# A change to a kernel

A Trainium2 kernel in raw Bass. Each change is traced through the code before it is run; then its result is given, and at the end why.

## The inputs

From the reference program:

~~~python
kernel_name = 'mk_adj_preln_d2_adj_r2_5f3689'
~~~

The reference program's inputs, by name, type and shape:

~~~text
x: float32 [4096, 128]
adj: float32 [4096, 4096]
L0_gnn_weight: float32 [128, 128]
L0_gnn_bias: float32 [128]
L1_gnn_context: float32 [4096, 256]
L1_gnn_W_common: float32 [128, 256]
L1_gnn_w_left: float32 [128]
L1_gnn_b_left: float32 []
L1_gnn_w_right: float32 [128]
L1_gnn_b_right: float32 []
~~~

## The kernel

This version passes the check below. Parts that the changes do not touch are left out, as marked.

~~~python
# ... lines 1 to 3 stand in the diff
F32 = mybir.dt.float32
F16 = mybir.dt.float16
BF16 = mybir.dt.bfloat16
I8 = mybir.dt.int8
ALU = mybir.AluOpType
ACT = mybir.ActivationFunctionType
AX_X = mybir.AxisListType.X
RMAX = bass.bass_isa.ReduceOp.max
P = 128
Q = 32
NQ = P // Q
L = 4
CH = L * P
XSLOTS = 4
# ... lines 18 to 23 stand in the diff
ARTANH_CLIP = 1.0 - 1e-7
LN_EPS = 1e-5
SLOPE = 0.2
SCALE = 4096.0
class Steps:
    def __init__(self, eng, sem, base=0):
        self.eng, self.sem, self.base, self.n = eng, sem, base, 0
    def __call__(self, ins):
        self.n += 1
        ins.then_inc(self.sem, 1)
        self.eng.wait_ge(self.sem, self.base + self.n)
def bass_two_graph_layers(nc, x, adj, weight, bias, context, w_common, w_left, b_left, w_right, b_right, out):
    N, D = x.shape
    C = context.shape[1]
    NK = N // P
    NC = N // CH
    TH = NC * HALVES
    GW = 2 * D + 2
    assert D == P and NC % 2 == 0 and NC >= 4 and w_common.shape == (P, C)
    with ExitStack() as ctx:
        def sb(name, shape, dt):
            return ctx.enter_context(nc.sbuf_tensor(name, shape, dt))
        def sem(name):
            return ctx.enter_context(nc.semaphore(name))
        mask = sb("mask", [P, NC, NK, CH], I8)
        h2_room = sb("h2_room", [P, NK * D * 4], I8)
        phase_1_bytes = NK * D * 4 + XSLOTS * CH * L * 4 + TSLOTS * CH * 4
        phase_2_bytes = 2 * NK * GW * 2 + 3 * 2 * L * CH * 2
        room = sb("room", [P, max(phase_1_bytes, phase_2_bytes) + CH * 4], I8)
        relu_u = sb("relu_u", [P, L, D], F32)
# ... lines 54 to 67 stand in the diff
            for s in shape:
                n *= s
            v = tensor[:, offset:offset + n * size].bitcast(dt)
            if len(shape) == 2:
                v = v.rearrange("p (a b) -> p a b", a=shape[0])
            if len(shape) == 3:
                v = v.rearrange("p (a b c) -> p a b c", a=shape[0], b=shape[1])
            return v
        o = 0
        xt = view(room, o, [NK, D], F32)
        o += NK * D * 4
        loaded = view(room, o, [XSLOTS, L * NQ, L * Q], F32)
        o += XSLOTS * CH * L * 4
        turned = view(room, o, [TSLOTS, CH], F32)
# ... lines 82 to 100 left out
        neg_part = view(h2_room, o, [2, GW], F32)
        o += 2 * GW * 4
        y = view(h2_room, o, [L, D], F32)
        o += L * D * 4
# ... lines 105 to 138 stand in the diff
        zeroed, ident_made, powers_made = sem("ident_zeroed"), sem("ident_made"), sem("powers_made")
        adj_in = [sem(f"adj_loaded_{s}") for s in range(XSLOTS)]
        block_turned, block_multiplied, half_signed = sem("block_turned"), sem("block_multiplied"), sem("half_signed")
        dve_step, pool_step, weight_heads, weights_summed = (sem("dve_step"), sem("pool_step"), sem("weight_heads"),
# ... lines 143 to 149 stand in the diff
        mx_done, mx_squared, mx_copied = sem("mx_done"), sem("mx_squared"), sem("mx_copied")
        roots_asked, roots_done = sem("roots_asked"), sem("roots_done")
# ... lines 152 to 162 stand in the diff
        shrunk_ready, tanh_ready = sem("shrunk_ready"), sem("tanh_ready")
        xk_loaded, x1_ready, x1_stored = sem("xk_loaded"), sem("x1_ready"), sem("x1_stored")
        var_ready, std_ready, norm2_ready, h2_ready = (sem("var_ready"), sem("std_ready"), sem("norm2_ready"),
# ... lines 166 to 179 left out
        x_l, cx_l = (t.rearrange("(s b l q) d -> l b q s d", b=NQ, l=L, q=Q) for t in (x, context))
# ... lines 181 to 201 left out
        def by_l(t, l, j=None):
            v = t.rearrange("p (s l) d -> p l s d", l=L)[:, l]
            return v if j is None else v[:, j * L:(j + 1) * L]
# ... lines 205 to 207 left out
        groups = [(u // 2, u % 2, [L * s + u // 2 for s in range(L * (u % 2), L * (u % 2) + L)])
                  for u in range(NK // L)]
        NG = len(groups)
        assert NK // L // 2 == L
# ... lines 212 to 221 stand in the diff
                for b in range(NQ):
                    sp.dma_start(os[b], xk[b * Q:(b + 1) * Q]).then_inc(x1_stored, 16)
            def load_x(p):
                if not (isinstance(p, int) and p == 0):
                    sp.wait_ge(x1_stored, p * (16 * NQ))
                    sp.wait_ge(h2_ready, p)
                xs = pick(x_n, p)
                for b in range(NQ):
                    sp.dma_start(xk[b * Q:(b + 1) * Q], xs[b]).then_inc(xk_loaded, 16)
            def load(c, _):
                rows = pick(adj_n, c)
                for g in range(NC):
                    if not (isinstance(c, int) and c == 0 and g < XSLOTS):
                        sp.wait_ge(block_turned, c * NK + L * (g - XSLOTS + 1))
# ... lines 236 to 241 stand in the diff
                        load_x(c - 1)
            chunked(sp, load)
            store_x1(NC - 2)
            load_x(NC - 1)
            def neg_left_row(c, parity):
                sp.dma_start(nl[parity], (nl_dram[c * L:(c + 1) * L] if isinstance(c, int) else
                                          nl_dram[bass.ds(c * L, L)]).rearrange("(a l) p -> a (l p)", a=1)
                             .broadcast_to([P, CH])).then_inc(nl_loaded[parity], 16)
            def rows_out(p):
                os = pick(out_n, p)
                for b in range(NQ):
                    sp.dma_start(x1k[b * Q:(b + 1) * Q], os[b]).then_inc(x1_loaded, 16)
# ... lines 254 to 266 left out
            sp.wait_ge(x1_stored, NC * 16 * NQ)
# ... lines 268 to 273 left out
            rows_out(NC - 2)
            rows_out(NC - 1)
# ... lines 276 to 281 stand in the diff
            pool.wait_ge(zeroed, 1)
            nc.gpsimd.affine_select(out=ident[:], in_=ident[:], compare_op=ALU.not_equal, fill=1.0, base=0,
                                    pattern=[[-1, P]], channel_multiplier=1).then_inc(ident_made, 1)
            pool.dma_start(Wc, w_common).then_inc(context_weights_in, 16)
            for n, w in enumerate((w_left, w_right)):
                pool.dma_start(wlr[:, n:n + 1], w.rearrange("(d a) -> d a", a=1)).then_inc(context_weights_in, 16)
            for n, w in enumerate((b_left, b_right)):
                pool.dma_start(wlr[:, 2 + n:3 + n], w.broadcast_to([P, 1])).then_inc(context_weights_in, 16)
            pool.wait_ge(powers_made, 1)
            inv_root, root = (powers[:, n:n + 1] for n in (0, L))
            def power(dst, src, exponent):
                n = src.shape[1]
                return nc.gpsimd.tensor_tensor(dst, src, exponent.broadcast_to([P, n]), ALU.pow)
            pool.wait_ge(bias_summed, 1)
            power(post[:, 1:2], post[:, 0:1], root)
            power(post[:, 3:4], post[:, 0:1], inv_root).then_inc(bias_powers, 1)
# ... lines 298 to 324 stand in the diff
            pool.wait_ge(weight_cols, 1)
            for g in range(NC):
                ks, place_of = (slice(n * L, n * L + L) for n in (g, (g - 1) % NC))
                scaled, head, rest = h2[:, place_of, :], G[0][:, ks, 0:D], G[0][:, ks, D:2 * D]
# ... lines 329 to 339 left out
            def last_steps(c, parity):
# ... lines 341 to 348 left out
                pool.wait_ge(x1_loaded, c * (16 * NQ) + 16 * NQ)
                nc.gpsimd.tensor_tensor(y, y, x1k, ALU.add).then_inc(y_ready, 1)
            chunked(pool, last_steps)
        @block.tensor
        def _(pe):
            pe.wait_ge(ident_made, 1)
            pe.wait_ge(weights_in, 16 * 3)
            pe.transpose(ps_W[:, 0:P], W_in, ident[:]).then_inc(small_turned, 1)
# ... lines 357 to 367 stand in the diff
                    pe.wait_ge(h_ready, L * (u + 1))
                    if u >= 2:
                        pe.wait_ge(hT_copied, u - 1)
                    for n, k in enumerate(groups[u][2]):
                        mm = pe.transpose(ps_hT[u % 2][:, n * P:(n + 1) * P], h[:, k, :], ident[:])
                    mm.then_inc(hT_turned, 1)
                if u >= 1:
                    t = u - 1
                    pe.wait_ge(hT_copied, t + 1)
                    if t >= 2:
# ... lines 378 to 405 stand in the diff
                    pe.wait_ge(relu_ready, p)
                    pe.wait_ge(u_squared, p)
                for l in range(L):
                    mm = pe.transpose(support[:, l, :], support_T[:, l * P:(l + 1) * P], ident[:])
                mm.then_inc(support_turned, 1)
            def product(c, parity):
                number = isinstance(c, int)
                if not number or c >= 2:
                    pe.wait_ge(support_copied, c - 1)
                for k in range(NK):
                    pe.wait_ge(block_turned, c * NK + k + 1)
                    if number and c == 0:
                        pe.wait_ge(xt_ready, k + 1)
                    pe.matmul(acc[parity], xt[:, k, :], turned[:, k % TSLOTS, :],
# ... lines 420 to 428 stand in the diff
                number = isinstance(c, int)
                for g in range(NC):
                    pe.wait_ge(parts_ready, c * NC + g + 1)
                    for t in range(L):
# ... lines 433 to 439 left out
                        for kk in range(L):
# ... lines 441 to 444 left out
                            for w, part in ((0, neg), (1, pos)):
                                mm = pe.matmul(ps[:, 2 * t + w, 0:GW], part[slot(c, g)][:, kk, t * P:(t + 1) * P],
                                               G[w][:, k, :], start=(k == 0), stop=(k == NK - 1))
                        if g == NC - 1:
                            mm.then_inc(rows_summed, 1)
                        elif t == L - 1:
                            mm.then_inc(parts_used, 1)
            chunked(pe, attend)
        @block.scalar
        def _(act):
# ... lines 455 to 464 stand in the diff
                    act.wait_ge(mx_done, u - 1)
                nc.scalar.activation(hT[:, u % 2, :], ps_hT[u % 2], ACT.Copy).then_inc(hT_copied, 1)
# ... lines 467 to 475 stand in the diff
                    nc.scalar.activation(h[:, k, :], x_in[:, k, :], ACT.Relu, bias=sv[:, 3, k:k + 1],
                                         scale=sv[:, 2, k:k + 1]).then_inc(h_ready, 1)
                if u >= 1:
                    copy_hT(u - 1)
                if u >= 2:
                    copy_mx(u - 2)
# ... lines 482 to 508 stand in the diff
                    act.wait_ge(block_multiplied, p * NK + NK)
                    if not (isinstance(p, int) and p == 0):
                        act.wait_ge(support_turned, p)
                    nc.scalar.activation(support_T[:], acc_of[0], ACT.Copy).then_inc(support_copied, 1)
                def squares():
                    act.wait_ge(relu_ready, p + 1)
                    nc.scalar.activation(sq1, support, ACT.Square).then_inc(u_squared, 1)
                    nc.scalar.activation(sq2, relu_u[:], ACT.Square).then_inc(relu_squared, 1)
                def tanh():
                    act.wait_ge(shrunk_ready, p + 1)
                    nc.scalar.activation(post[:, 28:32], post[:, 24:28], ACT.Tanh).then_inc(tanh_ready, 1)
                def normed():
                    act.wait_ge(norm2_ready, p + 1)
                    if isinstance(p, int) and p == NC - 1:
                        act.wait_ge(rest0_ready, 1)
                    for l in range(L):
                        dst = (h2[:, row + l, :] if isinstance(p, int) else
                               h2[:, bass.ds(row + l, 1), :].rearrange("p o d -> p (o d)"))
                        ins = nc.scalar.activation(dst, xk[:, l, :], ACT.Relu, bias=post[:, 36 + l:37 + l],
                                                   scale=post[:, 48 + l:49 + l])
                    ins.then_inc(h2_ready, 1)
                return {0: copy, 4: squares, 8: tanh, 13: normed}
            acc_of = [None]
            def signs(c, parity):
                number = isinstance(c, int)
# ... lines 534 to 549 stand in the diff
            acc_of[0] = acc[1]
            last = post_steps(NC - 1)
            last[0]()
            last[4]()
            def edges(c, parity):
                number = isinstance(c, int)
                mc = mask[:, c] if number else mask[:, bass.ds(c, 1)].rearrange("p o k i -> p (o k) i")
                for g in range(NC):
                    if number and c == 0:
                        act.wait_ge(h2_ready, g + 1)
                        for k in range(g * L, g * L + L):
                            nc.scalar.activation(G[1][:, k, 0:D], h2[:, k, :], ACT.Copy,
                                                 scale=s1_col[:, k:k + 1]).then_inc(head_ready, 1)
# ... lines 563 to 572 left out
                    nc.scalar.activation(neg[slot(c, g)], mc[:, g * L:(g + 1) * L, :], ACT.Relu,
                                         scale=4.0).then_inc(edges_ready, 1)
# ... lines 575 to 590 left out
            def scale_rows(p):
                for t in range(L):
# ... lines 593 to 595 left out
                    nc.scalar.activation(neg_part[:, t % 2, :], ps[:, 2 * t, 0:GW], ACT.Copy,
                                         scale=cols(b_col, p * L + t, 1)).then_inc(neg_scaled, 1)
# ... lines 598 to 601 left out
        def _(dve):
            v = nc.vector
            step = Steps(dve, dve_step)
            def affine0(l):
                dve.wait_ge(rstd0_ready, l + 1)
                v.scalar_tensor_tensor(out=cols_l(sv[:, 3, :], l), in0=by_l(mv0, l)[:, :, 0], scalar=-1.0,
                                       in1=cols_l(sv[:, 2, :], l), op0=ALU.mult, op1=ALU.mult).then_inc(
                    affine_ready, 1)
            for l in range(L):
                dve.wait_ge(x_in_sem[l], 16 * NQ)
                ks = range(l, NK, L)
# ... lines 613 to 617 left out
                for k in ks:
                    ins = v.bn_aggr(mv0[:, k, :], stats0[:, k, :])
# ... lines 620 to 641 stand in the diff
                    dve.wait_ge(h_squared, u + 1)
                    v.reduce_sum(cols_l(sv[:, 5, :], l, j), by_l(x_in, l, j), AX_X)
                if u >= 2:
                    l, j, ks = groups[u - 2]
# ... lines 646 to 654 stand in the diff
                step(v.tensor_scalar(p, n, cap, None, ALU.min))
                v.tensor_scalar(lo, p, 1.0, None, ALU.add)
                v.tensor_scalar(hi, p, -1.0, 1.0, ALU.mult, ALU.add).then_inc(act_asked, 1)
# ... lines 658 to 663 left out
                dve.wait_ge(act_done, asked)
                step(v.tensor_tensor(lo, lo, hi, ALU.subtract))
                step(v.scalar_tensor_tensor(out=s, in0=lo, scalar=-0.5, in1=s, op0=ALU.mult, op1=ALU.add))
                step(v.tensor_tensor(s, s, m, ALU.mult))
# ... lines 668 to 674 stand in the diff
            step(v.tensor_scalar(P1, sv[:, 11, :], MAX_NORM, None, ALU.min))
            step(v.tensor_tensor(X2, P1, P1, ALU.mult))
            step(v.tensor_tensor(P1, P1, sv[:, 25, :], ALU.mult))
            XY = sv[:, 16, :]
# ... lines 679 to 691 left out
            step(v.tensor_tensor(T2, A, B, ALU.mult))
            step(v.tensor_tensor(T2, T2, MB, ALU.mult))
            step(v.scalar_tensor_tensor(out=T1, in0=T2, scalar=2.0, in1=T1, op0=ALU.mult, op1=ALU.add))
# ... lines 695 to 739 stand in the diff
                chain = Steps(dve, dve_step, p * POST + step.n)
                UI, RN, INV, F, VN, TH_, TF, CO = (post[:, a:b] for a, b in (
                    (8, 12), (12, 16), (16, 20), (20, 24), (24, 28), (28, 32), (32, 36), (56, 60)))
                def relu():
                    dve.wait_ge(support_turned, p + 1)
                    v.tensor_scalar(relu_u[:], support, 0.0, None, ALU.max).then_inc(relu_ready, 1)
                def sums():
                    dve.wait_ge(u_squared, p + 1)
                    v.reduce_sum(post[:, 0:4], sq1, AX_X)
                    dve.wait_ge(relu_squared, p + 1)
                    chain(v.reduce_sum(post[:, 4:8], sq2, AX_X))
                    v.tensor_scalar(post[:, 0:8], post[:, 0:8], MIN_NORM2, None, ALU.max).then_inc(sums_ready, 1)
                def shrink():
                    dve.wait_ge(norms_ready, p + 1)
                    chain(v.tensor_scalar(F, UI, ARTANH_RIM, 1.0, ALU.mult, ALU.min))
                    v.tensor_tensor(VN, F, RN, ALU.mult).then_inc(shrunk_ready, 1)
                def residual():
                    dve.wait_ge(tanh_ready, p + 1)
                    v.reciprocal(INV, VN)
                    chain(v.scalar_tensor_tensor(out=TF, in0=TH_, scalar=MAX_NORM, in1=F, op0=ALU.min, op1=ALU.mult))
                    chain(v.tensor_tensor(CO, TF, INV, ALU.mult))
                    dve.wait_ge(xk_loaded, p * (16 * NQ) + 16 * NQ)
                    for l in range(L):
                        ins = v.scalar_tensor_tensor(out=xk[:, l, :], in0=relu_u[:, l, :], scalar=CO[:, l:l + 1],
                                                     in1=xk[:, l, :], op0=ALU.mult, op1=ALU.add)
                    ins.then_inc(x1_ready, 1)
                def spread():
                    dve.wait_ge(x1_ready, p + 1)
                    for l in range(L):
                        ins = v.bn_stats(stats[:, l, :], xk[:, l, :])
                    chain(ins)
                    v.memset(post[:, 61:62], 0.0)
                    for l in range(L):
                        ins = v.bn_aggr(mv[:, l, :], stats[:, l, :])
                    chain(ins)
                    v.tensor_scalar(post[:, 40:44], mv[:, :, 1], LN_EPS, None, ALU.add).then_inc(var_ready, 1)
                def affine():
                    dve.wait_ge(std_ready, p + 1)
                    if not first:
                        dve.wait_ge(h2_ready, p)
                    v.scalar_tensor_tensor(out=post[:, 36:40], in0=mv[:, :, 0], scalar=-1.0, in1=post[:, 48:52],
                                           op0=ALU.mult, op1=ALU.mult).then_inc(norm2_ready, 1)
                    chain_len[0] = chain.n
                return {6: relu, 10: sums, 14: shrink, 18: residual, 21: spread, 25: affine}
# ... lines 784 to 802 stand in the diff
            last = [f for _, f in sorted(post_steps(NC - 1).items())]
# ... lines 804 to 809 stand in the diff
            dve.wait_ge(weight_heads, 1)
            for w, s_col in ((0, s0_col), (1, s1_col)):
                ins = v.tensor_tensor(G[w][:, :, 2 * D + 1], s_col[:], G[w][:, :, 2 * D], ALU.subtract)
# ... lines 813 to 820 left out
            def split(c, parity):
                number = isinstance(c, int)
# ... lines 823 to 865 left out
def kernel(**inputs):
# ... lines 867 to 871 left out
    arrays, args = {}, []
    for name in _INS:
# ... lines 874 to 877 left out
        args.append(nc.dram_tensor(f"in_{name}_dram", a.shape, _mybir.dt.from_np(a.dtype), kind="ExternalInput").ap())
    for i, (shape, dtype) in enumerate(_OUTS):
        dt = _mybir.dt.from_np(_np.dtype(dtype))
        args.append(nc.dram_tensor(f"out_{i}_dram", shape, dt, kind="ExternalOutput").ap())
# ... lines 882 to 884 left out
~~~

## The check

Each version is built for the chip and then run in the instruction-level simulator with its race detector on. The run must end, and the outputs must be finite and agree with the reference within bounds. A version can fail by a data race, a semaphore race, a deadlock, NaN or inf, wrong values, a read of memory that it has not written, or a refusal by the build. The simulator fills memory that was never written with NaN and refuses most reads of bytes that still belong to an earlier tile. The race detector takes semaphore waits and drains, with what follows from them, as order. Queue order serves between TensorE's matmuls and transposes, except in the row-tile case below; on another engine it does not order a compute instruction's write after an earlier compute instruction's read, whatever the distance. It also counts as data races, when nothing orders them, two engines on one PSUM bank and 32-partition quadrant, reads included; two matmuls from different row tiles of one tiling mode into one bank and quadrant; and two Pool instructions in which different Q7 cores both read or both write the same 16 partitions, the cores being counted from each operand's start partition. A wait on an engine's compute instruction covers its earlier compute instructions. Most reads of SBUF or PSUM bytes last written under another tensor's name are refused, padding included.

## Change 1, to the kernel above

~~~diff
--- before.py
+++ after.py
@@ -1,3 +1,4 @@
+import math
 from contextlib import ExitStack
 import concourse.bass as bass
 from concourse import mybir
@@ -18,6 +19,8 @@
 HB = 2
 HALVES = L // HB
 TSLOTS = 4
+XT_AHEAD = 4
+BESIDE = 8
 MIN_NORM2 = 1e-30
 MAX_NORM = 1.0 - 1e-5
 ARTANH_RIM = 6.103033822758835
@@ -54,14 +57,14 @@
         xk = sb("xk", [P, L, D], F32)
         ident = sb("ident", [P, P], F32)
         r_col = sb("r_col", [P, NK], F32)
-        a_col = sb("a_col", [P, NK], F32)
-        b_col = sb("b_col", [P, NK], F32)
-        s1_col = sb("s1_col", [P, NK], F32)
-        s0_col = sb("s0_col", [P, NK], F32)
+        factors = sb("factors", [P, 4, NK], F32)
+        a_col, b_col, s1_col, s0_col = (factors[:, n, :] for n in range(4))
         post = sb("post", [P, 64], F32)
         stats = sb("stats", [P, L, 6], F32)
         mv = sb("mv", [P, L, 2], F32)
         powers = sb("powers", [P, 2 * L], F32)
+        euler = sb("euler", [P, 1], F32)
+        constants = sb("constants", [P, 3], F32)
         def view(tensor, offset, shape, dt):
             size = {F32: 4, F16: 2, BF16: 2}[dt]
             n = 1
@@ -105,34 +108,31 @@
         x1k = view(h2_room, o, [L, D], F32)
         nl = [nl_even, nl_odd]
         scratch = mask[:, :, :, :].rearrange("p c k i -> p (c k i)")
-        place = [NK * CH]
+        place = [NC * NK * CH]
         for n, slots in enumerate((pos, neg, pos, neg)):
             slots.append(view(scratch, n * L * CH * 2, [L, CH], BF16))
         def tmp(shape):
             n = 4
             for d in shape:
                 n *= d
-            place[0] += n
-            assert place[0] <= NC * NK * CH
-            return view(scratch, place[0] - n, shape, F32)
-        x_in, h, mx, cx = tmp([NK, D]), tmp([NK, D]), tmp([NK, D]), tmp([NK, C])
-        W_in, WT, WTb, b_colv, hb_colv = tmp([D]), tmp([D]), tmp([1]), tmp([1]), tmp([1])
+            place[0] -= n
+            assert place[0] >= NK * CH
+            return view(scratch, place[0], shape, F32)
+        cx, v_rows, w_wide, lr, extreme = tmp([NK, C]), tmp([2, C]), tmp([2, P]), tmp([2, NK]), tmp([NK])
+        neg_l, wlr, Wc = tmp([NK]), tmp([4]), tmp([C])
+        x_in, h, mx = tmp([NK, D]), tmp([NK, D]), tmp([NK, D + 1])
+        W_in, WT, b_colv, hb_colv = tmp([D]), tmp([D + 1]), tmp([1]), tmp([1])
         bias_b, hb, b_sq = tmp([D]), tmp([D]), tmp([D])
-        Wc, wlr, vc = tmp([C]), tmp([4]), tmp([2, 2])
-        hT, cxT, fb = tmp([2, L * P]), tmp([2, L * P]), tmp([2, D])
+        hT, fb = tmp([2, L * P]), tmp([XT_AHEAD, D])
         stats0, mv0 = tmp([NK, 6]), tmp([NK, 2])
-        sv = tmp([26, NK])
-        nlT, l_col = tmp([P]), tmp([NK])
+        sv, table_cells = tmp([26, NK]), tmp([5])
+        products = x_in.rearrange("p k d -> p (k d)")[:, 0:BESIDE * C].rearrange("p (k c) -> p k c", c=C)
         ps = ctx.enter_context(nc.psum_tensor("ps", [P, 8, 512], F32))
         acc = [ps[:, 0, :], ps[:, 1, :]]
         support, sq1, sq2 = (ps[:, n, :].rearrange("p (l d) -> p l d", l=L) for n in (5, 6, 7))
         ps_hT = [ps[:, 0, :], ps[:, 1, :]]
-        ps_mx = [ps[:, n, :].rearrange("p (l d) -> p l d", l=L) for n in (2, 3)]
-        ps_mb = ps[:, 4, 0:NK]
-        ps_W, ps_v = ps[:, 5, 0:P + 1], ps[:, 5, P + 4:P + 8]
-        ps_lr = ps[:, 5, 256:256 + 2 * NK]
-        ps_cxT = [ps[:, 6, :], ps[:, 7, :]]
-        ps_nl = ps[:, 4, 128:128 + P]
+        ps_mx = [ps[:, n:n + 2, 0:2 * (D + 1)].rearrange("p n (a d) -> p n a d", a=2) for n in (2, 6)]
+        ps_v, ps_W = ps[:, 4, :], ps[:, 5, 0:P + 1]
         nl_dram = nc.dram_tensor("neg_left", (NK, P), F32, kind="Internal").ap()
         weights_in, context_weights_in = sem("weights_in"), sem("context_weights_in")
         x_in_sem, cx_in = [sem(f"x_loaded_{l}") for l in range(L)], [sem(f"context_loaded_{l}") for l in range(L)]
@@ -143,7 +143,7 @@
                                                             sem("weights_summed"))
         bias_summed, bias_powers, bias_tanh, bias_ready = (sem("bias_summed"), sem("bias_powers"), sem("bias_tanh"),
                                                            sem("bias_ready"))
-        small_turned, wt_copied, wtb_made = sem("small_turned"), sem("wt_copied"), sem("wtb_made")
+        small_turned, wt_copied, w_widened = sem("small_turned"), sem("wt_copied"), sem("w_widened")
         var0_ready, rstd0_ready, affine_ready, h_ready = (sem("var0_ready"), sem("rstd0_ready"), sem("affine_ready"),
                                                           sem("h_ready"))
         hT_turned, hT_copied, h_squared = sem("hT_turned"), sem("hT_copied"), sem("h_squared")
@@ -152,11 +152,8 @@
         act_asked, act_done = sem("act_asked"), sem("act_done")
         tangent_scales, fb_ready, xt_ready = sem("tangent_scales"), sem("fb_ready"), sem("xt_ready")
         v_made, v_copied = sem("v_made"), sem("v_copied")
-        cx_turned, cx_copied, lr_made = sem("context_turned"), sem("context_copied"), sem("lr_made")
-        rmax_part, rmax_all = sem("rmax_part"), sem("rmax_all")
-        nl_ready, nl_turned, nl_copied, nl_stored = (sem("nl_ready"), sem("nl_turned"), sem("nl_copied"),
-                                                     sem("nl_stored"))
-        expo_asked, expo_done = sem("expo_asked"), sem("expo_done")
+        beside_step, rmax_all, nl_stored, factors_ready = (sem("beside_step"), sem("rmax_all"), sem("nl_stored"),
+                                                           sem("factors_ready"))
         support_copied, support_turned = sem("support_copied"), sem("support_turned")
         relu_ready, u_squared, relu_squared = sem("relu_ready"), sem("u_squared"), sem("relu_squared")
         sums_ready, norms_ready = sem("sums_ready"), sem("norms_ready")
@@ -212,10 +209,11 @@
         block = ctx.enter_context(nc.Block())
         @block.sync
         def _(sp):
-            for t, src, into in ((x_in, x_l, x_in_sem), (cx, cx_l, cx_in)):
+            def load_nodes(t, src, into):
                 for l in range(L):
                     for b in range(NQ):
                         sp.dma_start(by_l(t, l)[b * Q:(b + 1) * Q], src[l, b]).then_inc(into[l], 16)
+            load_nodes(x_in, x_l, x_in_sem)
             def store_x1(p):
                 sp.wait_ge(x1_ready, p + 1)
                 os = pick(out_n, p)
@@ -236,6 +234,8 @@
                     for b in range(NQ):
                         sp.dma_start(loaded[b * Q:(b + 1) * Q, g % XSLOTS], rows[g, b]).then_inc(
                             adj_in[g % XSLOTS], 16)
+                    if isinstance(c, int) and c == 0 and g == XSLOTS - 1:
+                        load_nodes(cx, cx_l, cx_in)
                     if g == 1 and not (isinstance(c, int) and c < 2):
                         store_x1(c - 2)
                     if g == 3 and not (isinstance(c, int) and c < 1):
@@ -276,6 +276,9 @@
             sp.wait_ge(out_stored, NC * 16 * NQ)
         @block.gpsimd
         def _(pool):
+            nc.gpsimd.memset(euler[:], math.e)
+            for n, value in enumerate((SLOPE, SCALE, 0.0)):
+                nc.gpsimd.memset(constants[:, n:n + 1], value)
             nc.gpsimd.memset(powers[:, 0:L], -0.5)
             nc.gpsimd.memset(powers[:, L:2 * L], 0.5).then_inc(powers_made, 1)
             nc.gpsimd.memset(ident[:], 0.0).then_inc(zeroed, 1)
@@ -298,27 +301,85 @@
             for l in range(L):
                 pool.wait_ge(var0_ready, l + 1)
                 power(cols_l(sv[:, 2, :], l), cols_l(sv[:, 0, :], l), inv_root).then_inc(rstd0_ready, 1)
-            for u, (l, j, ks) in enumerate(groups):
-                pool.wait_ge(h_ready, L * (u + 1))
-                nc.gpsimd.tensor_tensor(by_l(x_in, l, j), by_l(h, l, j), by_l(h, l, j), ALU.mult).then_inc(h_squared, 1)
-            for n, rows in enumerate((2, 1)):
-                pool.wait_ge(roots_asked, n + 1)
-                ss = sv[:, 5:5 + rows, :].rearrange("p a k -> p (a k)")
-                inv = sv[:, 24:24 + rows, :].rearrange("p a k -> p (a k)")
-                power(inv, ss, inv_root).then_inc(roots_done, 1)
-                pool.wait_ge(roots_done, 2 * n + 1)
-                power(ss, ss, root).then_inc(roots_done, 1)
-            pool.wait_ge(rmax_part, 1)
-            nc.gpsimd.partition_all_reduce(post[:, 63:64], post[:, 62:63], P, RMAX).then_inc(rmax_all, 1)
-            pool.wait_ge(nl_copied, 1)
-            pool.dma_start(nl_dram, nlT[0:NK, :]).then_inc(nl_stored, 16)
+            pool.wait_ge(context_weights_in, 16 * 5)
+            nc.gpsimd.tensor_copy(w_wide, wlr[:, 0:2].unsqueeze(2).broadcast_to([P, 2, P])).then_inc(w_widened, 1)
+            for u in range(NG + 2):
+                if u < NG:
+                    l, j, ks = groups[u]
+                    pool.wait_ge(h_ready, L * (u + 1))
+                    nc.gpsimd.tensor_tensor(by_l(x_in, l, j), by_l(h, l, j), by_l(h, l, j), ALU.mult).then_inc(
+                        h_squared, 1)
+                if u >= 2:
+                    l, j, ks = groups[u - 2]
+                    pool.wait_ge(mx_copied, u - 1)
+                    pool.wait_ge(h_squared, u - 1)
+                    got = by_l(mx, l, j)[:, :, 0:D]
+                    nc.gpsimd.tensor_tensor(by_l(h, l, j), got, got, ALU.mult).then_inc(mx_squared, 1)
+            side = Steps(pool, beside_step)
+            def left_or_right(w, part):
+                ks = slice(part * BESIDE, (part + 1) * BESIDE)
+                if w == 0 and part == 0:
+                    pool.wait_ge(v_copied, 1)
+                    pool.wait_ge(roots_asked, 1)
+                    for l in range(L):
+                        pool.wait_ge(cx_in[l], 16 * NQ)
+                side(nc.gpsimd.tensor_tensor(products, cx[:, ks, :],
+                                             v_rows[:, w, :].unsqueeze(1).broadcast_to([P, BESIDE, C]), ALU.mult))
+                n = C // 2
+                while n:
+                    dst = products[:, :, 0:n] if n > 1 else lr[:, w, ks].unsqueeze(2)
+                    side(nc.gpsimd.tensor_tensor(dst, products[:, :, 0:n], products[:, :, n:2 * n], ALU.add))
+                    n //= 2
+            def exponents():
+                tt = nc.gpsimd.tensor_tensor
+                side(tt(r_col[:], lr[:, 1, :], wlr[:, 3:4].broadcast_to([P, NK]), ALU.add))
+                side(tt(lr[:, 0, :], lr[:, 0, :], wlr[:, 2:3].broadcast_to([P, NK]), ALU.add))
+                side(tt(neg_l, constants[:, 2:3].broadcast_to([P, NK]), lr[:, 0, :], ALU.subtract))
+                pool.dma_start(nl_dram.rearrange("k p -> p k"), neg_l, allow_slow_non_contiguous=True).then_inc(
+                    nl_stored, 16)
+                for k in range(1, NK):
+                    so_far = r_col[:, 0:1] if k == 1 else extreme[:, k % 2:k % 2 + 1]
+                    side(nc.gpsimd.tensor_scalar(extreme[:, 1 - k % 2:2 - k % 2], r_col[:, k:k + 1], so_far, None,
+                                                 ALU.max))
+                nc.gpsimd.partition_all_reduce(extreme[:, 2:3], extreme[:, NK % 2:NK % 2 + 1], P, RMAX).then_inc(rmax_all, 1)
+                pool.wait_ge(rmax_all, 1)
+                R = extreme[:, 2:3].broadcast_to([P, NK])
+                side(tt(a_col, lr[:, 0, :], R, ALU.add))
+                side(tt(s1_col, r_col[:], R, ALU.subtract))
+                side(tt(b_col, a_col, constants[:, 0:1].broadcast_to([P, NK]), ALU.mult))
+                side(tt(s0_col, s1_col, constants[:, 0:1].broadcast_to([P, NK]), ALU.mult))
+                nc.gpsimd.tensor_scalar(lr[:, 0, :], a_col, 0.0, None, ALU.max)
+                side(nc.gpsimd.tensor_scalar(extreme, a_col, 0.0, SLOPE, ALU.min, ALU.mult))
+                side(tt(lr[:, 0, :], lr[:, 0, :], extreme, ALU.add))
+                side(tt(a_col, a_col, lr[:, 0, :], ALU.subtract))
+                side(tt(b_col, b_col, lr[:, 0, :], ALU.subtract))
+            def exponentials(n):
+                two = factors[:, 2 * n:2 * n + 2, :].rearrange("p a k -> p (a k)")
+                side(nc.gpsimd.tensor_tensor(two, euler[:].broadcast_to([P, 2 * NK]), two, ALU.pow))
+                if n == 1:
+                    nc.gpsimd.tensor_tensor(two, two, constants[:, 1:2].broadcast_to([P, 2 * NK]), ALU.mult).then_inc(
+                        factors_ready, 1)
+                    pool.wait_ge(nl_stored, 16)
+            parts = [(left_or_right, (w, part)) for w in range(2) for part in range(NK // BESIDE)]
+            parts += [(exponents, ()), (exponentials, (0,)), (exponentials, (1,))]
+            def beside(n=1):
+                for _ in range(n):
+                    if parts:
+                        f, args = parts.pop(0)
+                        f(*args)
+            beside(4)
             def norms(p):
                 pool.wait_ge(sums_ready, p + 1)
                 nc.gpsimd.tensor_tensor(post[:, 8:16], post[:, 0:8], powers[:], ALU.pow).then_inc(norms_ready, 1)
             def inverse_std(p):
                 pool.wait_ge(var_ready, p + 1)
                 nc.gpsimd.tensor_tensor(post[:, 48:52], post[:, 40:44], powers[:, 0:L], ALU.pow).then_inc(std_ready, 1)
-            with pool.Fori(0, NC - 1) as p:
+            for p in range(4):
+                norms(p)
+                beside()
+                inverse_std(p)
+                beside()
+            with pool.Fori(4, NC - 1) as p:
                 norms(p)
                 inverse_std(p)
             norms(NC - 1)
@@ -357,11 +418,9 @@
             pe.wait_ge(bias_ready, 1)
             pe.matmul(ps_W[:, P:P + 1], W_in, hb_colv, start=True, stop=True).then_inc(small_turned, 1)
             pe.wait_ge(wt_copied, 1)
-            pe.wait_ge(wtb_made, 1)
-            pe.wait_ge(context_weights_in, 16 * 5)
-            for hf in range(2):
-                mm = pe.matmul(ps_v[:, 2 * hf:2 * hf + 2], Wc[:, hf * P:(hf + 1) * P], wlr[:, 0:2], start=True,
-                               stop=True)
+            pe.wait_ge(w_widened, 1)
+            for w in range(2):
+                mm = pe.matmul(ps_v[:, w * C:(w + 1) * C], w_wide[:, w, :], Wc, start=True, stop=True)
             mm.then_inc(v_made, 1)
             for u in range(NG + 1):
                 if u < NG:
@@ -378,28 +437,8 @@
                         pe.wait_ge(mx_copied, t - 1)
                     for n, k in enumerate(groups[t][2]):
                         lhs = hT[:, t % 2, n * P:(n + 1) * P]
-                        pe.matmul(ps_mx[t % 2][:, n, :], lhs, WT, start=True, stop=True)
-                        mm = pe.matmul(ps_mb[:, k:k + 1], lhs, WTb, start=True, stop=True)
+                        mm = pe.matmul(ps_mx[t % 2][:, n // 2, n % 2, :], lhs, WT, start=True, stop=True)
                     mm.then_inc(mx_done, 1)
-            pe.wait_ge(v_copied, 1)
-            for l in range(L):
-                pe.wait_ge(cx_in[l], 16 * NQ)
-            for u in range(NK // 2 + 1):
-                if u < NK // 2:
-                    if u >= 2:
-                        pe.wait_ge(cx_copied, u - 1)
-                    for n in range(4):
-                        mm = pe.transpose(ps_cxT[u % 2][:, n * P:(n + 1) * P],
-                                          cx[:, 2 * u + n // 2, (n % 2) * P:(n % 2 + 1) * P], ident[:])
-                    mm.then_inc(cx_turned, 1)
-                if u >= 1:
-                    t = u - 1
-                    pe.wait_ge(cx_copied, t + 1)
-                    for n in range(4):
-                        k = 2 * t + n // 2
-                        mm = pe.matmul(ps_lr[:, 2 * k:2 * k + 2], cxT[:, t % 2, n * P:(n + 1) * P],
-                                       vc[:, n % 2, :], start=(n % 2 == 0), stop=(n % 2 == 1))
-            mm.then_inc(lr_made, 1)
             def turn_support(p):
                 pe.wait_ge(support_copied, p + 1)
                 if not (isinstance(p, int) and p == 0):
@@ -420,9 +459,6 @@
                               start=(k == 0), stop=(k == NK - 1)).then_inc(block_multiplied, 1)
                     if k == 4 and not (number and c == 0):
                         turn_support(c - 1)
-                    if k == 8 and number and c == 0:
-                        pe.wait_ge(nl_ready, 1)
-                        pe.transpose(ps_nl[0:NK, :], sv[:, 23, :], ident[:]).then_inc(nl_turned, 1)
             chunked(pe, product)
             turn_support(NC - 1)
             def attend(c, parity):
@@ -455,10 +491,10 @@
             act.dma_start(W_in, weight).then_inc(weights_in, 16)
             act.dma_start(b_colv, bias.rearrange("(d a) -> d a", a=1)).then_inc(weights_in, 16)
             act.dma_start(bias_b, bias.rearrange("(a d) -> a d", a=1).broadcast_to([P, D])).then_inc(weights_in, 16)
-            act.wait_ge(small_turned, 1)
-            nc.scalar.activation(WT, ps_W[:, 0:P], ACT.Copy).then_inc(wt_copied, 1)
             act.wait_ge(bias_powers, 1)
             nc.scalar.activation(post[:, 2:3], post[:, 1:2], ACT.Tanh).then_inc(bias_tanh, 1)
+            act.wait_ge(small_turned, 2)
+            nc.scalar.activation(WT, ps_W, ACT.Copy).then_inc(wt_copied, 1)
             def copy_hT(u):
                 act.wait_ge(hT_turned, u + 1)
                 if u >= 2:
@@ -467,9 +503,8 @@
             def copy_mx(u):
                 l, j, ks = groups[u]
                 act.wait_ge(mx_done, u + 1)
-                act.wait_ge(h_squared, u + 1)
-                nc.scalar.activation(by_l(h, l, j), ps_mx[u % 2], ACT.Square).then_inc(mx_squared, 1)
-                nc.scalar.activation(by_l(mx, l, j), ps_mx[u % 2], ACT.Copy).then_inc(mx_copied, 1)
+                nc.scalar.activation(by_l(mx, l, j).rearrange("p (n a) d -> p n a d", a=2), ps_mx[u % 2],
+                                     ACT.Copy).then_inc(mx_copied, 1)
             for u, (l, j, ks) in enumerate(groups):
                 act.wait_ge(affine_ready, l + 1)
                 for k in ks:
@@ -482,27 +517,24 @@
             copy_hT(NG - 1)
             copy_mx(NG - 2)
             copy_mx(NG - 1)
-            def copy_cx(u):
-                act.wait_ge(cx_turned, u + 1)
-                nc.scalar.activation(cxT[:, u % 2, :], ps_cxT[u % 2], ACT.Copy).then_inc(cx_copied, 1)
             act.wait_ge(v_made, 1)
-            nc.scalar.activation(vc.rearrange("p a b -> p (a b)"), ps_v, ACT.Copy).then_inc(v_copied, 1)
-            todo = list(range(NK // 2))
-            def some_cx(n):
-                for _ in range(n):
-                    copy_cx(todo.pop(0))
-            some_cx(4)
-            for n, (fn, row, rows) in enumerate(((ACT.Ln, 8, 2), (ACT.Tanh, 11, 1), (ACT.Ln, 8, 2))):
-                act.wait_ge(act_asked, n + 1)
-                nc.scalar.activation(sv[:, row:row + rows, :], sv[:, row:row + rows, :], fn).then_inc(act_done, 1)
-                if n < 2:
-                    some_cx(2 if n == 0 else 8)
-            some_cx(len(todo))
+            nc.scalar.activation(v_rows.rearrange("p a b -> p (a b)"), ps_v, ACT.Copy).then_inc(v_copied, 1)
+            act.wait_ge(powers_made, 1)
+            for n, (asked, count, fn, row, rows, done) in enumerate((
+                    (roots_asked, 1, ACT.Sqrt, 5, 2, roots_done), (act_asked, 1, ACT.Ln, 8, 2, act_done),
+                    (act_asked, 2, ACT.Tanh, 11, 1, act_done), (roots_asked, 2, ACT.Sqrt, 5, 1, roots_done),
+                    (act_asked, 3, ACT.Ln, 8, 2, act_done))):
+                nc.scalar.activation(table_cells[:, n:n + 1], powers[:, L:L + 1], fn)
+                act.wait_ge(asked, count)
+                nc.scalar.activation(sv[:, row:row + rows, :], sv[:, row:row + rows, :], fn).then_inc(done, 1)
+            def bias_part(k):
+                if k >= XT_AHEAD:
+                    act.wait_ge(xt_ready, k - XT_AHEAD + 1)
+                nc.scalar.activation(fb[:, k % XT_AHEAD, :], hb, ACT.Copy, scale=sv[:, 14, k:k + 1]).then_inc(
+                    fb_ready, 1)
             act.wait_ge(tangent_scales, 1)
-            for k in range(NK):
-                if k >= 2:
-                    act.wait_ge(xt_ready, k - 1)
-                nc.scalar.activation(fb[:, k % 2, :], hb, ACT.Copy, scale=sv[:, 14, k:k + 1]).then_inc(fb_ready, 1)
+            for k in range(XT_AHEAD):
+                bias_part(k)
             def post_steps(p):
                 row = p * L
                 def copy():
@@ -534,16 +566,14 @@
                 acc_of[0] = acc[1 - parity]
                 steps = {} if number and c == 0 else post_steps(c - 1)
                 mc = mask[:, c] if number else mask[:, bass.ds(c, 1)].rearrange("p o k i -> p (o k) i")
-                if number and c == 1:
-                    act.wait_ge(nl_stored, 16)
                 for half in range(TH):
                     act.wait_ge(block_turned, c * NK + HB * (half + 1))
                     slots = half % HALVES * HB
                     nc.scalar.activation(mc[:, half * HB:(half + 1) * HB, :], turned[:, slots:slots + HB, :],
                                          ACT.Sign).then_inc(half_signed, 1)
-                    if number and c == 0 and half == 8:
-                        act.wait_ge(expo_asked, 1)
-                        nc.scalar.activation(sv[:, 16:20, :], sv[:, 16:20, :], ACT.Exp).then_inc(expo_done, 1)
+                    if number and c == 0:
+                        for k in range(XT_AHEAD + half * HB, min(NK, XT_AHEAD + (half + 1) * HB)):
+                            bias_part(k)
                     if half in steps:
                         steps[half]()
             chunked(act, signs)
@@ -620,22 +650,33 @@
                 step(ins)
                 v.tensor_scalar(cols_l(sv[:, 0, :], l), by_l(mv0, l)[:, :, 1], LN_EPS, None, ALU.add).then_inc(
                     var0_ready, 1)
+                if l == 1:
+                    dve.wait_ge(bias_tanh, 1)
+                    step(v.scalar_tensor_tensor(out=post[:, 4:5], in0=post[:, 2:3], scalar=MAX_NORM,
+                                                in1=post[:, 3:4], op0=ALU.min, op1=ALU.mult))
+                    v.tensor_scalar(hb_colv, b_colv, post[:, 4:5], None, ALU.mult).then_inc(bias_ready, 1)
                 if l == 0:
                     dve.wait_ge(weights_in, 16 * 3)
                     step(v.tensor_tensor(b_sq, bias_b, bias_b, ALU.mult))
                     step(v.reduce_sum(post[:, 0:1], b_sq, AX_X))
                     v.tensor_scalar(post[:, 0:1], post[:, 0:1], MIN_NORM2, None, ALU.max).then_inc(bias_summed, 1)
             affine0(L - 1)
-            dve.wait_ge(bias_tanh, 1)
-            step(v.scalar_tensor_tensor(out=post[:, 4:5], in0=post[:, 2:3], scalar=MAX_NORM, in1=post[:, 3:4],
-                                        op0=ALU.min, op1=ALU.mult))
-            v.tensor_scalar(hb_colv, b_colv, post[:, 4:5], None, ALU.mult).then_inc(bias_ready, 1)
             step(v.tensor_scalar(hb, bias_b, post[:, 4:5], None, ALU.mult))
             step(v.tensor_tensor(b_sq, hb, hb, ALU.mult))
             step(v.reduce_sum(post[:, 5:6], b_sq, AX_X))
             b2 = post[:, 5:6]
-            dve.wait_ge(small_turned, 2)
-            v.tensor_copy(WTb, ps_W[:, P:P + 1]).then_inc(wtb_made, 1)
+            def turn_block(c, k):
+                g, l = k // L, k % L
+                if l == 0:
+                    dve.wait_ge(adj_in[g % XSLOTS], c * (16 * NQ * NC // XSLOTS) + 16 * NQ * (g // XSLOTS + 1))
+                if not (isinstance(c, int) and c == 0 and k < TSLOTS):
+                    dve.wait_ge(block_multiplied, c * NK + k - TSLOTS + 1)
+                    if k % HB == 0:
+                        dve.wait_ge(half_signed, c * TH + (k - TSLOTS) // HB + 1)
+                v.transpose(
+                    turned[:, k % TSLOTS, :].rearrange("p (l b i) -> p b l i", l=L, b=NQ),
+                    loaded[:, g % XSLOTS, :, l * Q:(l + 1) * Q].rearrange("p (b l) q -> p b l q", b=NQ)).then_inc(
+                    block_turned, 1)
             for u in range(NG + 2):
                 if u < NG:
                     l, j, ks = groups[u]
@@ -646,9 +687,8 @@
                     dve.wait_ge(mx_squared, u - 1)
                     ins = v.reduce_sum(cols_l(sv[:, 6, :], l, j), by_l(h, l, j), AX_X)
             step(ins)
-            dve.wait_ge(mx_done, NG)
-            step(v.tensor_copy(sv[:, 7, :], ps_mb))
-            HN, MN, MB, P1, X2, T1, T2 = (sv[:, n, :] for n in (5, 6, 7, 10, 12, 13, 14))
+            HN, MN, P1, X2, T1, T2 = (sv[:, n, :] for n in (5, 6, 10, 12, 13, 14))
+            MB = mx[:, :, D]
             def artanh_over(n, inv, dst, cap, asked):
                 lo, hi = sv[:, 8, :], sv[:, 9, :]
                 p, q, s, m = sv[:, 15, :], sv[:, 20, :], sv[:, 21, :], sv[:, 22, :]
@@ -668,7 +708,10 @@
                 step(v.scalar_tensor_tensor(out=lo, in0=lo, scalar=0.5, in1=s, op0=ALU.mult, op1=ALU.add))
                 step(v.tensor_tensor(dst, lo, inv, ALU.mult))
             v.tensor_scalar(sv[:, 5:7, :], sv[:, 5:7, :], MIN_NORM2, None, ALU.max).then_inc(roots_asked, 1)
-            dve.wait_ge(roots_done, 2)
+            for k in range(TSLOTS):
+                turn_block(0, k)
+            dve.wait_ge(roots_done, 1)
+            step(v.reciprocal(sv[:, 24:26, :], sv[:, 5:7, :]))
             artanh_over(HN, sv[:, 24, :], T1, ARTANH_CLIP, 1)
             v.tensor_tensor(sv[:, 11, :], T1, MN, ALU.mult).then_inc(act_asked, 1)
             dve.wait_ge(act_done, 2)
@@ -695,45 +738,16 @@
             step(v.tensor_tensor(T2, B, B, ALU.mult))
             step(v.scalar_tensor_tensor(out=HN, in0=T2, scalar=b2, in1=T1, op0=ALU.mult, op1=ALU.add))
             v.tensor_scalar(HN, HN, MIN_NORM2, None, ALU.max).then_inc(roots_asked, 1)
-            dve.wait_ge(roots_done, 4)
+            dve.wait_ge(roots_done, 2)
+            step(v.reciprocal(sv[:, 24, :], HN))
             artanh_over(HN, sv[:, 24, :], T1, MAX_NORM, 3)
             v.tensor_tensor(T2, B, T1, ALU.mult)
             v.tensor_tensor(T1, A, T1, ALU.mult).then_inc(tangent_scales, 1)
             dve.wait_ge(tangent_scales, 1)
-            for k in range(NK):
+            def tangent(k):
                 dve.wait_ge(fb_ready, k + 1)
-                if k == 0:
-                    dve.wait_ge(mx_copied, NC)
-                v.scalar_tensor_tensor(out=xt[:, k, :], in0=mx[:, k, :], scalar=T1[:, k:k + 1], in1=fb[:, k % 2, :],
-                                       op0=ALU.mult, op1=ALU.add).then_inc(xt_ready, 1)
-            E1, E0, EA, EB = (sv[:, n, :] for n in (16, 17, 18, 19))
-            R = post[:, 63:64]
-            def left_right():
-                lr = ps_lr.rearrange("p (k w) -> p w k", w=2)
-                dve.wait_ge(lr_made, 1)
-                dve.wait_ge(context_weights_in, 16 * 5)
-                v.tensor_scalar(r_col[:], lr[:, 1], wlr[:, 3:4], None, ALU.add)
-                step(v.tensor_scalar(l_col, lr[:, 0], wlr[:, 2:3], None, ALU.add))
-                v.tensor_scalar(sv[:, 23, :], l_col, -1.0, None, ALU.mult).then_inc(nl_ready, 1)
-                v.reduce_max(post[:, 62:63], r_col[:], AX_X).then_inc(rmax_part, 1)
-            def exponents():
-                dve.wait_ge(nl_turned, 1)
-                v.tensor_copy(nlT[0:NK, :], ps_nl[0:NK, :]).then_inc(nl_copied, 1)
-                dve.wait_ge(rmax_all, 1)
-                v.tensor_scalar(EA, l_col, R, None, ALU.add)
-                step(v.tensor_scalar(E1, r_col[:], R, None, ALU.subtract))
-                v.tensor_scalar(E0, E1, SLOPE, None, ALU.mult)
-                step(v.tensor_scalar(EB, EA, SLOPE, None, ALU.mult))
-                step(v.tensor_tensor(sv[:, 13, :], EA, EB, ALU.max))
-                v.tensor_tensor(EA, EA, sv[:, 13, :], ALU.subtract)
-                v.tensor_tensor(EB, EB, sv[:, 13, :], ALU.subtract).then_inc(expo_asked, 1)
-            def weights():
-                dve.wait_ge(expo_done, 1)
-                v.tensor_copy(a_col[:], EA)
-                v.tensor_copy(b_col[:], EB)
-                v.tensor_scalar(s1_col[:], E1, SCALE, None, ALU.mult)
-                step(v.tensor_scalar(s0_col[:], E0, SCALE, None, ALU.mult))
-            at_chunk_0 = {4: left_right, 12: exponents, 24: weights}
+                v.scalar_tensor_tensor(out=xt[:, k, :], in0=mx[:, k, 0:D], scalar=T1[:, k:k + 1],
+                                       in1=fb[:, k % XT_AHEAD, :], op0=ALU.mult, op1=ALU.add).then_inc(xt_ready, 1)
             POST = 6
             def post_steps(p):
                 first = isinstance(p, int) and p == 0
@@ -784,19 +798,12 @@
             chain_len = [0]
             def turn(c, parity):
                 number = isinstance(c, int)
-                steps = at_chunk_0 if number and c == 0 else post_steps(c - 1)
+                steps = {} if number and c == 0 else post_steps(c - 1)
                 for k in range(NK):
-                    g, l = k // L, k % L
-                    if l == 0:
-                        dve.wait_ge(adj_in[g % XSLOTS], c * (16 * NQ * NC // XSLOTS) + 16 * NQ * (g // XSLOTS + 1))
                     if not (number and c == 0 and k < TSLOTS):
-                        dve.wait_ge(block_multiplied, c * NK + k - TSLOTS + 1)
-                        if k % HB == 0:
-                            dve.wait_ge(half_signed, c * TH + (k - TSLOTS) // HB + 1)
-                    v.transpose(
-                        turned[:, k % TSLOTS, :].rearrange("p (l b i) -> p b l i", l=L, b=NQ),
-                        loaded[:, g % XSLOTS, :, l * Q:(l + 1) * Q].rearrange("p (b l) q -> p b l q", b=NQ)).then_inc(
-                        block_turned, 1)
+                        turn_block(c, k)
+                    if number and c == 0:
+                        tangent(k)
                     if k in steps:
                         steps[k]()
             chunked(dve, turn)
@@ -804,6 +811,7 @@
             last.pop(0)()
             last.pop(0)()
             dve.wait_ge(block_multiplied, NC * NK)
+            dve.wait_ge(factors_ready, 1)
             for w, s_col in ((0, s0_col), (1, s1_col)):
                 ins = v.tensor_copy(G[w][:, :, 2 * D], s_col[:])
             ins.then_inc(weight_heads, 1)
~~~

### Trace

1. Hunks in order.
- Constants XT_AHEAD=4 and BESIDE=8. `factors` replaces four columns; `euler` and `constants` are new.
- Scratch is now cut from the top of `mask` downwards. cxT, vc, nlT, l_col and WTb go; v_rows, w_wide, lr, extreme, neg_l and table_cells come. mx and WT gain a column, and fb has four slots.
- PSUM: ps_mx uses banks 2,3 and 6,7; ps_v is bank 4; ps_W stays in bank 5.
- Semaphores: w_widened, beside_step and factors_ready are new. The lr, nl-turn and expo ones go.
- SP: context loads move behind the first four adjacency loads.
- Pool: mx squares, the left/right dot products, exponents and exponentials are added; roots are removed.
- PE: widened v matmuls and 129-column mx matmuls; context transposes and the nl transpose are removed.
- ACT: Sqrt joins the table chain, and bias parts run among the chunk 0 signs.
- DVE: bias moves into l==1, `turn_block` is split out, tangents run in chunk 0, and the left/right work is removed.

2. Sizes. `assert NK // L // 2 == L` gives NK=32, NC=8, NG=8. The two context halves of P columns give C=256. SBUF from the printed lines: 131072 + 16384 + room (57600+2048) = 207104; relu_u and xk bring 211200, ident 211712, r_col 211840, factors 212352, post 212608, stats 212704, mv 212736, powers 212768, euler and constants 212784. With 32-byte padding it is 212832. The Trainium skill's SBUF page gives about 208 KiB usable, or 212992. It fits, unless the left-out lines 82 to 100 allocate more; the printed code around them makes views.

3. Scratch addresses, from 131072 down: cx at 98304, v_rows 96256, w_wide 95232, lr 94976, extreme 94848, neg_l 94720, wlr 94704, Wc 93680, x_in 77296, h 60912, mx 44400, W_in through b_sq down to 41828, hT 37732, fb 35684, stats0 34916, mv0 34660, sv 31332, table_cells 31312. The floor is 16384, so the assert holds. Mask chunk c begins at 16384c. Chunk 0 touches no scratch, chunk 1 reaches sv, chunk 4 reaches `products` (77296 to 85488), chunk 5 reaches lr, extreme and neg_l, and chunks 6 and 7 are cx.

4. Can a sign write overtake Pool work? `parts` has 8+3=11 entries. Four run before norms(0), then two per p: parts 4,5 at p=0, parts 6,7 at p=1, exponents and exponentials(0) at p=2, exponentials(1) at p=3. Part 7 precedes norms(2) and inverse_std(2); DVE waits `std_ready` 3 at k=25 of chunk 3, before any chunk 4 `block_turned`, and ACT waits on that. So products and cx are dead in time. lr and extreme end at p=2. neg_l's DMA is awaited by `pool.wait_ge(nl_stored, 16)` before inverse_std(3), which gates chunk 4, ahead of chunk 5. The same chain reaches SP's later read of nl_dram through `x1_ready`.

5. Same-engine ACT hazard: bias parts read hb and sv row 14, and later signs overwrite them. DVE's tangent waits `fb_ready, k + 1` for all 32 in chunk 0, and its chunk 1 transposes follow; the signs wait on those. Ordered by waits, table_cells included.

6. Start-up cycle? ACT: Tanh after bias_powers, then `small_turned, 2`. PE's second increment needs bias_ready, which DVE gives at l==1 after bias_tanh. bias_powers comes from Pool after bias_summed, given at l==0. Pool reaches it before its var0 waits. No cycle. b_colv is covered by the weights_in wait at l==0. w_widened follows `context_weights_in, 16 * 5`, so PE's removed wait on Wc is covered.

7. Bank use: group t writes four 129-column outputs, two per bank, in banks 2,3 or 6,7; each matmul starts and stops alone, so clearing bits loses nothing (the PSUM page says bits, not data, are cleared). At t=2 PE waits `mx_copied, t - 1`=1, group 0's copy. ACT copies the other pair. ps_v's two halves fill bank 4, read after v_made. Bank 5's WT copy precedes support through wt_copied.

8. Pool squares: at u=2 it waits mx_copied 1 and h_squared 1, then overwrites h of group 0. PE's transpose of that h is behind the matmul that mx_copied followed; Pool's own read is awaited. ACT at u issues `copy_mx(u - 2)`, so mx_copied u-1 arrives; the tail copies serve u=8,9. DVE waits mx_squared, which also covers `MB = mx[:, :, D]`.

9. Products overwrite x_in. `roots_asked, 1` is given by DVE after its last reduction of x_in. The tree runs n=128 down to 1, each step awaited through `side`; the last writes lr[:, w, ks]. All eight k per part, four parts, two w: lr is full.

10. Extreme: k=1 writes column 0 from r_col; k=2 reads 0 and writes 1; k=31 reads 1 and writes 0. The reduction takes column NK%2=0. R is read by two awaited adds before `extreme` is overwritten. Leaky value: max(a,0)+0.2·min(a,0) equals the old max(EA,EB) with slope 0.2. pow(e, ·) stands for Exp, and the second pair is multiplied by 4096. Constants and euler are covered by the powers_made wait. The order a,b,s1,s0 fits the slices 0:2 and 2:4. neg_l is 0−l, stored as [k,p], as the old transpose gave.

11. ACT chain against DVE: Sqrt(roots 1), Ln(1), Tanh(2), Sqrt(roots 2), Ln(3). DVE asks in that order, and waits roots_done 1 and 2. The reciprocals give rows 24 and 25 from the roots, as pow −0.5 did. The dummy table reads take powers = 0.5, valid for each function. The Sqrt table error near the artanh cap is a question; the ScalarE page reports 58 ULP on hardware, small against a check with bounds, and it does not settle the simulator's value.

12. Chunk 0 loop. DVE pre-turns blocks 0 to 3 (block_turned 4). ACT issues bias parts 0 to 3, then half 0 on block_turned 2, then bias part 4 on xt_ready 1 and part 5 on xt_ready 2. DVE tangents 0 to 3 run; k=4 needs block_multiplied 1 (xt_ready 1) and half_signed 1: both come. Half 6 gives parts 16,17 on xt_ready 13,14; DVE reaches tangents 12,13 with parts from half 4. Half 13 gives 30,31. fb slot k%4 is reused after tangent k−4. No cycle. POST still counts six chain steps, and step.n no longer changes in chunk 0.

13. Remaining consumers: DVE waits factors_ready; ACT's s1_col and r_col reads follow via std_ready and norm2_ready. SP's context loads have no wait behind which Pool could be stuck.

14. Nothing found fails. The riskiest new access is Pool's use of scratch under the mask chunks, closed by inverse_std(2) and (3) gating DVE's transposes. Residual doubt is the narrow space total and the accuracy near the cap. The forecast is that it passes.

Verdict before the run: it passes the check (chance of passing: 82 in 100).

### Result

The version passed the check.

## Why change 1 passed

A near version failed with a data race:

~~~text
RaceCondition: Single-core race (core 0)
WRITE(mask) without proper synchronization with prior op READ(mask) which is Pool instruction #42, but this WRITE is only synchronized with Pool instructions through #41.
Prior Instruction I-832 :  PL TensorTensor wait:S[context_loaded_3]>=64 out=[dt.float32@mask_set+13444:[[32768, 128], [1, 2048]]] in=[dt.float32@mask_set+4096:[[32768, 128], [1, 2048]], dt.float32@mask_set+12288:[[32768, 128], [0, 8], [1, 256]]] op=AluOpType.mult  update:S[beside_step]++1
[cut]
~~~

From that version to this one:

~~~diff
--- before.py
+++ after.py
@@ -109,5 +109,5 @@
         nl = [nl_even, nl_odd]
         scratch = mask[:, :, :, :].rearrange("p c k i -> p (c k i)")
-        place = [NK * CH]
+        place = [NC * NK * CH]
         for n, slots in enumerate((pos, neg, pos, neg)):
             slots.append(view(scratch, n * L * CH * 2, [L, CH], BF16))
@@ -116,7 +116,7 @@
             for d in shape:
                 n *= d
-            place[0] += n
-            assert place[0] <= NC * NK * CH
-            return view(scratch, place[0] - n, shape, F32)
+            place[0] -= n
+            assert place[0] >= NK * CH
+            return view(scratch, place[0], shape, F32)
         cx, v_rows, w_wide, lr, extreme = tmp([NK, C]), tmp([2, C]), tmp([2, P]), tmp([2, NK]), tmp([NK])
         neg_l, wlr, Wc = tmp([NK]), tmp([4]), tmp([C])
~~~

The risk is Pool work moved beside the main loop. Its buffers are cut from `mask`, which ACT's signs fill at 16384 bytes a chunk. Rule, from the code and the checker's statement: a sign must follow Pool's last access to its chunk through a wait.

The near version cut upward from `place = [NK * CH]`. So `cx` began at byte 16384 (`mask_set+4096` in fp32) and filled chunks 1 and 2. Pool #42 is the first `products` multiply: `cx` from there, `v_rows` at 12288. The message shows the write ordered only through Pool #41; the writer is cut, likely ACT's chunk 1 `Sign`. Early chunk 1 signs wait on nothing after #42: DVE first waits for `norms_ready` at k=14 of chunk 1.

The upward lines also stand in the kernel before the change. There PE read `cx`, and its reads precede `product`, whose `block_multiplied` gates later transposes and signs.

Cutting down from `place = [NC * NK * CH]` puts `cx` in chunks 6 and 7 and `products` in 4 and 5. `cx` and `products` are last read in part 7, before `inverse_std(2)`; DVE waits for that in `affine`, at k=25 of chunk 3. `neg_l`'s DMA is awaited before `inverse_std(3)`, ahead of chunk 5.

The trace in hindsight. The forecast was right. Steps 3 and 4 decided it: the addresses and the `parts` schedule recount exactly, and they close the very risk that the near version hit. One slip: step 10 says "two awaited adds"; it is one add, `a_col`, and one subtract, `s1_col`, both awaited. The space total of 212832 against about 208 KiB recounts. Step 2's doubt over left-out allocations is settled by the build, and step 11's Sqrt accuracy is settled for the simulator only; on a chip it is not run. Step 2 rested on left-out lines for further allocations.

To carry over. When work is moved to run beside a loop and its scratch shares memory that the loop fills progressively, compute which iteration first overwrites each buffer, and find the wait that puts that write after the buffer's last reader.
